# A change to a kernel

A Trainium2 kernel in Tile. Each change is traced through the code before it is run; then its result is given, and at the end why.

## The inputs

From the reference program:

~~~python
kernel_name = 'mk_flamingo_gated_d1_seqx_r2_4d1db9'
~~~

The reference program's inputs, by name, type and shape:

~~~text
x: float32 [8, 512, 512]
ctx_1024: float32 [8, 512, 512]
g_xattn: float32 [1]
g_ffn: float32 [1]
L0_xattn_Wq: float32 [512, 512]
L0_xattn_bq: float32 [512]
L0_xattn_Wk: float32 [512, 512]
L0_xattn_bk: float32 [512]
L0_xattn_Wv: float32 [512, 512]
L0_xattn_bv: float32 [512]
L0_xattn_Wo: float32 [512, 512]
L0_xattn_bo: float32 [512]
L0_ffn_Wr: float32 [512, 8]
L0_ffn_br: float32 [8]
L0_ffn_W1: float32 [8, 512, 2048]
L0_ffn_b1: float32 [8, 2048]
L0_ffn_W2: float32 [8, 2048, 512]
L0_ffn_b2: float32 [8, 512]
~~~

## The kernel

This version passes the check below. Parts that the changes do not touch are left out, as marked.

~~~python
from contextlib import ExitStack
import concourse.bass as bass
import concourse.tile as tile
from concourse import mybir
from concourse.masks import make_identity
from concourse._compat import with_exitstack
F32 = mybir.dt.float32
BF16 = mybir.dt.bfloat16
I32 = mybir.dt.int32
AF = mybir.ActivationFunctionType
ALU = mybir.AluOpType
AX = mybir.AxisListType
PSUM = bass.MemoryType.PSUM
DRAM = bass.MemoryType.DRAM
P = 128
B, S, D = 8, 512, 512
NH, HD = 16, 32
QH = P // HD
DC = D // P
TT = S // P
NT = B * TT
E, HID = 8, 2048
HC = HID // P
CAP = 615
CH = 308
C2 = 2 * CH
NST = 5
COLS = [min(P, C2 - s * P) for s in range(NST)]
BL = 32
LB = [c // DC for c in COLS]
ROWS = [P, P, P, P, 112]
SPARE = NST * P
EPS = 1e-5
SCALE = 1.0 / float(HD) ** 0.5
BITS = 30
LEVEL = 3
NC = (1 << LEVEL) - 1
NONE = 1024
@with_exitstack
def gated_block(ctx: ExitStack, tc: tile.TileContext, a: dict, out: bass.AP):
    nc = tc.nc
    const = ctx.enter_context(tc.tile_pool(name="const", bufs=1))
    keep = ctx.enter_context(tc.tile_pool(name="keep", bufs=1))
    dram = ctx.enter_context(tc.tile_pool(name="dram", bufs=1, space=DRAM))
    ident = const.tile([P, P], F32, name="ident")
    make_identity(nc, ident)
    nhalf = const.tile([P, 1], F32, name="nhalf")
    nc.gpsimd.memset(nhalf, -0.5)
    def rows_of(ap, n, name):
        t = const.tile([P, n], F32, name=name)
        nc.sync.dma_start(out=t, in_=ap.partition_broadcast(P))
        return t
    logits = keep.tile([P, NT, E], F32, name="logits")
    probs_e = keep.tile([P, NT, E], F32, name="probs_e")
    gate = keep.tile([P, NT, E], F32, name="gate")
    xn_rows = dram.tile([B * S + SPARE, D + E], F32, name="xn_rows")
# ... lines 57 to 60 left out
    br_c = const.tile([P, 1], F32, name="br_c")
    wr = const.tile([P, DC, HD], F32, name="wr")
    wr_last = const.tile([P, DC, HD], F32, name="wr_last")
    for t in (br_c, wr, wr_last):
        nc.gpsimd.memset(t, 0.0)
    def iota(name, shape, pattern, base=0, per_row=0, dt=F32):
        t = const.tile(shape, dt, name=name)
        nc.gpsimd.iota(
            t, pattern, base=base, channel_multiplier=per_row, allow_small_or_imprecise_dtypes=True
        )
        return t
# ... lines 72 to 78 left out
    behind = const.tile([P, P], BF16, name="behind")
    nc.vector.tensor_scalar(behind, lane, row_no, -1.0, ALU.is_le, ALU.mult)
    all_p = const.tile([P, P], BF16, name="all_p")
    nc.gpsimd.memset(all_p, 1.0)
    ones = const.tile([P, NT], F32, name="ones")
    nc.gpsimd.memset(ones, 1.0)
    steps = iota("steps", [P, NC], [[1, NC]], base=1, dt=I32)
    def late_loads(none):
        for j in range(TT):
            nc.sync.dma_start(out=br_c[j * HD : j * HD + E, :], in_=a["br"].rearrange("(e o) -> e o", o=1))
        for t, name in ((wr, "Wr_p"), (wr_last, "Wr")):
            nc.sync.dma_start(out=t[:, :, :E], in_=a[name].rearrange("(c p) e -> p c e", p=P))
        for s in range(NST):
            r = slice(B * S + s * P, B * S + (s + 1) * P)
            nc.sync.dma_start(out=xn_rows[r, :D], in_=none)
            nc.sync.dma_start(out=xn_rows[r, D:], in_=none[:, :E])
            nc.sync.dma_start(out=out[r, :], in_=none)
    chosen = {}
    def choose_max(pool, b):
        mx = pool.tile([P, TT], F32, tag="mx", name="mx")
        lg = logits[:, b * TT : (b + 1) * TT, :]
        nc.vector.tensor_reduce(mx, lg, AX.X, ALU.max)
        pr = probs_e[:, b * TT : (b + 1) * TT, :]
        nc.vector.tensor_tensor(pr, lg, mx.unsqueeze(2).to_broadcast([P, TT, E]), ALU.subtract)
    def choose_exp(b):
        pr = probs_e[:, b * TT : (b + 1) * TT, :]
        nc.scalar.activation(pr, pr, AF.Exp)
    def choose_probs(pool, b):
        pr = probs_e[:, b * TT : (b + 1) * TT, :]
        sm = pool.tile([P, TT], F32, tag="sm", name="sm")
        nc.vector.tensor_reduce(sm, pr, AX.X, ALU.add)
        nc.vector.reciprocal(sm, sm)
        nc.vector.tensor_tensor(pr, pr, sm.unsqueeze(2).to_broadcast([P, TT, E]), ALU.mult)
        weight = pool.tile([P, TT, E], F32, tag="weight", name="weight")
        nc.gpsimd.tensor_scalar(weight, pr, tg_f, None, ALU.mult)
        nc.sync.dma_start(
            out=xn_rows[b * S : (b + 1) * S, D:].rearrange("(j p) e -> p j e", p=P), in_=weight
        )
    def choose_largest(pool, b, k):
        shape = [P, TT, E]
        p = probs_e[:, b * TT : (b + 1) * TT, :]
        if k:
            rest = pool.tile(shape, F32, tag="rest", name="rest", bufs=2)
            nc.vector.scalar_tensor_tensor(rest, chosen[b, 0], -2.0, p, ALU.mult, ALU.add)
            p = rest
        m = pool.tile([P, TT], F32, tag="m", name="m")
        nc.vector.tensor_reduce(m, p, AX.X, ALU.max)
        oh = chosen[b, k] = pool.tile(shape, F32, tag=f"oh{k}", name=f"oh{k}")
        nc.vector.tensor_tensor(oh, p, m.unsqueeze(2).to_broadcast(shape), ALU.is_equal)
        nc.vector.scalar_tensor_tensor(
            oh, oh, -float(E), e_m8.unsqueeze(1).to_broadcast(shape), ALU.mult, ALU.add
        )
        nc.vector.tensor_reduce(m, oh, AX.X, ALU.min)
        nc.vector.tensor_tensor(
            oh, e_m16.unsqueeze(1).to_broadcast(shape), m.unsqueeze(2).to_broadcast(shape), ALU.is_equal
        )
    def choose_gates(b):
        oh0, oh1 = chosen.pop((b, 0)), chosen.pop((b, 1))
        g = gate[:, b * TT : (b + 1) * TT, :]
        nc.vector.tensor_tensor(oh0, oh0, oh1, ALU.add)
        nc.vector.tensor_tensor(g, probs_e[:, b * TT : (b + 1) * TT, :], oh0, ALU.mult)
        nc.vector.scalar_tensor_tensor(g, oh0, -1.0, g, ALU.add, ALU.add)
    with ExitStack() as at:
        wts = at.enter_context(tc.tile_pool(name="wts", bufs=1))
        acts = at.enter_context(tc.tile_pool(name="acts", bufs=2))
        probs = at.enter_context(tc.tile_pool(name="probs", bufs=2))
        small = at.enter_context(tc.tile_pool(name="small", bufs=4))
        ps_s = at.enter_context(tc.tile_pool(name="ps_s", bufs=2, space=PSUM))
        ps_t = at.enter_context(tc.tile_pool(name="ps_t", bufs=2, space=PSUM))
        ps_p = at.enter_context(tc.tile_pool(name="ps_p", bufs=1, space=PSUM))
        ps_o = at.enter_context(tc.tile_pool(name="ps_o", bufs=1, space=PSUM))
        x_in, ctx_t, xn_t, q_t, k_t, v_s, o_t = {}, {}, {}, {}, {}, {}, {}
        w = {}
        def load_w(n, first=0, end=D):
            if first == 0:
                w[n] = wts.tile([P, DC, D], F32, name=f"w{n}")
            o = slice(first, end)
            nc.sync.dma_start(
                out=w[n][:, :, o], in_=a[f"W{n}_t"][:, o].rearrange("(c p) o -> p c o", p=P)
            )
        def load_ctx(b, parts=1):
            ctx_t[b] = acts.tile([P, DC, S], F32, tag="ctx_t", name=f"ctx_t{b}")
            src = a["ctx_t"][b].rearrange("(c p) s -> p c s", p=P)
            n = DC // parts
            for i in range(parts):
                r = slice(i * n, (i + 1) * n)
                nc.sync.dma_start(out=ctx_t[b][:, r, :], in_=src[:, r, :])
        def load_x(b, j, use, of=None):
            of = of or use
            t = acts.tile([P, D], F32, tag=f"x_{of}", name=f"x_{of}", bufs=2 + of)
            nc.sync.dma_start(out=t, in_=a["x1" if use == 1 else "x"][b, j * P : (j + 1) * P, :])
            x_in[use, b, j] = t
        def load_bias(n):
            t = wts.tile([P, DC], F32, name=f"b{n}")
            nc.sync.dma_start(out=t, in_=a[f"b{n}_t"])
            return t
        stat = {}
        def norm_stats(key, src):
            mv = small.tile([P, 2], F32, name="mv")
            st = small.tile([P, 6], F32, name="bnst")
            nc.vector.bn_stats(st, src)
            nc.vector.bn_aggr(mv, st)
            rstd = small.tile([P, 1], F32, name="rstd")
            nc.vector.tensor_scalar(rstd, mv[:, 1:2], EPS, None, ALU.add)
            nc.gpsimd.tensor_tensor(rstd, rstd, nhalf, ALU.pow)
            stat[key] = (src, mv, rstd)
        def norm_apply(key, to=None):
            src, mv, rstd = stat.pop(key)
            xn, of = src, src
            if to is not None:
                xn, of = to, src.rearrange("p (g k) -> p g k", g=DC)
            nc.vector.tensor_scalar(xn, of, mv[:, 0:1], rstd, ALU.subtract, ALU.mult)
            return xn
        pair_of, laid_n = {}, {}
        def apply_part(key, k, j):
            if j % 2 == 0:
                pair_of[k] = probs.tile([P, DC, 2, P], F32, tag="xn_q", name="xn_q", bufs=1)
            to = pair_of[k][:, :, j % 2, :]
            norm_apply(key, to)
            return to
        def lay(of, tag, bufs):
            to = probs.tile([P, DC, 2, P], F32, tag=tag, name=tag, bufs=bufs)
            for g in range(DC):
                nc.sync.dma_start(
                    out=to[g * BL : (g + 1) * BL].rearrange("p q h k -> p (q h k)"),
                    in_=of[:, g].rearrange("p h k -> p (h k)"),
                )
            return to
        def turn_squares(to, of):
            nc.vector.transpose(
                to.rearrange("p c (q j) -> p q c j", q=DC), of.rearrange("p q (c i) -> p q c i", c=DC)
            )
        def turned(src):
            pt = ps_t.tile([P, DC, P], F32, tag="pt", name="pt")
            for c in range(DC):
                nc.tensor.transpose(pt[:, c, :], src[:, c * P : (c + 1) * P], ident)
            return pt
        rows_n = {}
        def ln1_stats(b, j):
            norm_stats((1, b, j), x_in.pop((1, b, j)))
        def ln1_apply(b, j):
            key = (1, b, j)
            if b == 0:
                rows_n[key] = norm_apply(key)
                return
            apply_part(key, (1, b), j)
            if j % 2:
                laid_n[1, b] = lay(pair_of.pop((1, b)), "laid_n", 1)
        def ln1_turn(b, j):
            if j == 0:
                xn_t[b] = acts.tile([P, DC, S], F32, tag="xn_t", name=f"xn_t{b}")
            if b == 0:
                pt = turned(rows_n.pop((1, b, j)))
                nc.scalar.copy(xn_t[b][:, :, cols(j)], pt)
                return
            laid = laid_n.pop((1, b))
            for h in range(2):
                turn_squares(xn_t[b][:, :, cols(j + h)], laid[:, :, h])
        def ln2_stats(b, j):
            norm_stats((2, b, j), x_in[2, b, j])
        def ln2_apply(b, j):
            key, k = (2, b, j), (2, b)
            r = slice((b * TT + j) * P, (b * TT + j + 1) * P)
            x = x_in.pop(key)
            if b == B - 1:
                xn = acts.tile([P, D], F32, tag="x_1", name="xn", bufs=3)
                rows_n[key] = xn
                xn = norm_apply(key, xn.rearrange("p (g k) -> p g k", g=DC))
            else:
                xn = apply_part(key, k, j)
                if j % 2:
                    laid_n[k] = lay(pair_of.pop(k), "laid_n", 1)
            nc.sync.dma_start(out=out[r, :], in_=x)
            nc.sync.dma_start(out=xn_rows[r, :D].rearrange("p (g k) -> p g k", g=DC), in_=xn)
        def ln2_turn(b, j):
            if j == 0:
                rows_n[3, b] = probs.tile([P, DC, TT, P], F32, tag="xn2_t", name="xn2_t", bufs=1)
            if b == B - 1:
                pt = turned(rows_n.pop((2, b, j)))
                nc.scalar.copy(rows_n[3, b][:, :, j, :], pt)
                return
            laid = laid_n.pop((2, b))
            for h in range(2):
                turn_squares(rows_n[3, b][:, :, j + h, :], laid[:, :, h])
        def route(b):
            xt = rows_n.pop((3, b))
            pl = ps_o.tile([P, S], F32, tag="po", name="pl")[:, :P]
            for c in range(DC):
                for j in range(TT):
                    nc.tensor.matmul(
                        pl[j * HD : (j + 1) * HD, :],
                        lhsT=(wr_last if b == B - 1 else wr)[:, c, :],
                        rhs=xt[:, c, j, :],
                        start=(c == 0),
                        stop=(c == DC - 1),
                    )
            lt = small.tile([P, P], F32, name="lt", bufs=1)
            to = lt
            if b < B - 1:
                to, pl = lt.rearrange("p (j q) -> p q j", q=DC), pl.rearrange("p (q j) -> p q j", q=DC)
            nc.scalar.activation(to, pl, AF.Identity, bias=br_c)
            rows_n[4, b] = lt
        def route_turn(b):
            pl = ps_o.tile([P, S], F32, tag="po", name="pl_t")[:, :P]
            nc.tensor.transpose(pl, rows_n.pop((4, b)), ident)
            nc.vector.tensor_copy(
                logits[:, b * TT : (b + 1) * TT, :], pl.rearrange("p (j e) -> p j e", j=TT)[:, :, :E]
            )
        def group(lhs, rhs, ps=None):
            if ps is None:
                ps = ps_p.tile([P, S], F32, tag="pj", name="pj")
            for ic in range(DC):
                nc.tensor.matmul(ps, lhsT=lhs(ic), rhs=rhs(ic), start=(ic == 0), stop=(ic == DC - 1))
            return ps
        def cols(i):
            return slice(i * P, (i + 1) * P)
        def proj_q(b, c, ps=None):
            ps = group(lambda ic: w["q"][:, ic, cols(c)], lambda ic: xn_t[b][:, ic, :], ps)
            q_t[b, c] = acts.tile([P, S], F32, tag="q_t", name="q_t")
            nc.scalar.activation(q_t[b, c], ps, AF.Identity, bias=bq[:, c : c + 1], scale=SCALE)
        def proj_k(b, c, ps=None):
            ps = group(lambda ic: w["k"][:, ic, cols(c)], lambda ic: ctx_t[b][:, ic, :], ps)
            k_t[b, c] = acts.tile([P, S], F32, tag="k_t", name="k_t")
            nc.scalar.activation(
                k_t[b, c].rearrange("p (g c i) -> p c g i", g=DC, c=DC),
                ps.rearrange("p (c g i) -> p c g i", g=DC, c=DC),
                AF.Identity,
                bias=bk[:, c : c + 1],
            )
        def proj_v(b, j, ps=None):
            if j == 0:
                v_s[b] = acts.tile([P, TT, D], F32, tag="v_s", name=f"v_s{b}")
            ps = group(lambda ic: ctx_t[b][:, ic, cols(j)], lambda ic: w["v"][:, ic, :], ps)
            nc.vector.tensor_tensor(v_s[b][:, j, :], ps, bv_b, ALU.add)
        def add_bo(b, j):
            x = x_in[2, b, j]
            nc.gpsimd.tensor_tensor(x, x, bo_b, ALU.add)
        def proj_o(b, j, ps=None):
            x = x_in[2, b, j]
            ps = group(lambda ic: o_t[b][:, ic, cols(j)], lambda ic: w["o"][:, ic, :], ps)
            nc.vector.scalar_tensor_tensor(x, ps, tg_x, x, ALU.mult, ALU.add)
        p_sb, laid_p, p_t, sums = {}, {}, {}, {}
        def scores(u):
            b, c, qc = u
            if qc == 0:
                sums[b, c] = small.tile([P, TT, QH], F32, name="sums", bufs=2)
            ps = [ps_s.tile([P, 2, S], F32, tag="s", name="s") for _ in range(2)]
            for i in range(QH):
                r = slice(i * HD, (i + 1) * HD)
                nc.tensor.matmul(
                    ps[i // 2][:, i % 2, :],
                    lhsT=q_t[b, c][r, cols(qc)],
                    rhs=k_t[b, c][r, :],
                    start=True,
                    stop=True,
                )
            nm = small.tile([P, QH], F32, name="nm")
            for i in (1, 0):
                nc.vector.tensor_reduce(nm[:, 2 * i : 2 * i + 2], ps[i], AX.X, ALU.max, negate=True)
            return ps, nm
        def soften(u, ps, nm):
            b, c, qc = u
            by_part = probs.tile([P, DC, 2, P], F32, tag="by_part", name="by_part")
            p_sb[u] = probs.tile([P, 2, S], F32, tag="pr", name="pr")
            for i in (2, 3, 0, 1):
                of = ps[i // 2][:, i % 2, :]
                if i < 2:
                    to = p_sb[u][:, i, :].rearrange("p (c g k) -> p g c k", c=DC, g=DC)
                    of = of.rearrange("p (g c k) -> p g c k", c=DC, g=DC)
                else:
                    to, of = by_part[:, :, i - 2, :], of.rearrange("p (g k) -> p g k", g=DC)
                nc.scalar.activation(
                    to, of, AF.Exp, bias=nm[:, i : i + 1], accum_out=sums[b, c][:, qc, i : i + 1]
                )
            laid_p[u] = lay(by_part, "laid_p", 2)
        def turn_heads(u):
            b, c, qc = u
            if qc == 0:
                p_t[b, c] = [
                    probs.tile([P, TT, S], F32, tag=f"p_t{i}", name=f"p_t{i}", bufs=1) for i in range(QH)
                ]
            pr = p_sb.pop(u)
            for i in range(2):
                pt = turned(pr[:, i, :])
                nc.scalar.copy(
                    p_t[b, c][i][:, :, cols(qc)].rearrange("p c (q j) -> p c q j", q=DC),
                    pt.rearrange("p c (j q) -> p c q j", q=DC),
                )
        def turn_laid_heads(u):
            b, c, qc = u
            laid = laid_p.pop(u)
            for i in range(2, QH):
                turn_squares(p_t[b, c][i][:, :, cols(qc)], laid[:, :, i - 2])
        def weighted(b, c):
            if c == 0:
                o_t[b] = acts.tile([P, DC, S], F32, tag="o_t", name=f"o_t{b}")
            rc = small.tile([P, TT, QH], F32, name="rc", bufs=2)
            nc.vector.reciprocal(rc, sums.pop((b, c)))
            wide = small.tile([P, TT, QH, HD], F32, name="wide", bufs=1)
            nc.gpsimd.tensor_copy(wide, rc.unsqueeze(3).to_broadcast([P, TT, QH, HD]))
            po = ps_o.tile([P, S], F32, tag="po", name="po")
            pts = p_t.pop((b, c))
            for kc in range(TT):
                for i in range(QH):
                    h = QH * c + i
                    nc.tensor.matmul(
                        po[i * HD : (i + 1) * HD, :],
                        lhsT=v_s[b][:, kc, h * HD : (h + 1) * HD],
                        rhs=pts[i][:, kc, :],
                        start=(kc == 0),
                        stop=(kc == TT - 1),
                    )
            return po, wide
        def divide(b, c, po, wide):
            pt = ps_t.tile([P, TT, P], F32, tag="pt", name="pt_r")
            for qc in range(TT):
                nc.tensor.transpose(pt[:, qc, :], wide[:, qc, :, :].rearrange("p h d -> p (h d)"), ident)
            over = probs.tile([P, S], F32, tag="over", name="over", bufs=1)
            nc.scalar.copy(
                over.rearrange("p (t q j) -> p t q j", t=TT, q=DC),
                pt.rearrange("p t (j q) -> p t q j", q=DC),
            )
            nc.vector.tensor_tensor(o_t[b][:, c, :], po, over, ALU.mult)
        pre, main, more, late = {}, {}, {}, {}
        def put(table, b, t, f, *args):
            n = b * DC * TT + t
            assert n < B * DC * TT
            table.setdefault(n, []).append((f, *args))
        def put_ln2(b, b_at, project, apply, turn, when):
            for j in range(TT):
                put(more, b_at, project[j] - 4, add_bo, b, j)
                put(main, b_at, project[j], proj_o, b, j)
                put(pre, b_at, project[j] + 1, ln2_stats, b, j)
                put(pre, b_at, apply[j], ln2_apply, b, j)
            for k in range(2):
                put(late, b_at, turn[k], ln2_turn, b, 2 * k)
            put(more, b_at, when[0], route, b)
            put(more, b_at, when[1], route_turn, b)
            put(pre, b_at, when[2], choose_max, small, b)
            put(more, b_at, when[2], choose_exp, b)
            put(pre, b_at, when[3], choose_probs, small, b)
            if len(when) > 4:
                put(pre, b_at, when[4], choose_largest, small, b, 0)
                put(pre, b_at, when[5], choose_largest, small, b, 1)
                put(pre, b_at, when[6], choose_gates, b)
        for b in range(B):
            for c in range(DC):
                t = c * TT
                if b * DC + c + 1 < B * DC:
                    put(main, b, t, proj_q, *divmod(b * DC + c + 1, DC))
                    put(main, b, t + 1, proj_k, *divmod(b * DC + c + 1, DC))
                if b + 1 < B:
                    put(main, b, t + 2, proj_v, b + 1, c)
            if b + 1 < B:
                if b:
                    when = (19, 21, 22, 23, 25, 26, 27)
                    put_ln2(b - 1, b, (3, 7, 11, 15), (9, 10, 16, 17), (11, 18), when)
                for j, (at_stats, at_apply) in enumerate(((1, 3), (2, 4), (4, 6), (6, 7))):
                    put(pre, b, at_stats, ln1_stats, b + 1, j)
                    put(pre, b, at_apply, ln1_apply, b + 1, j)
                    if j % 2:
                        put(late, b, at_apply + 1, ln1_turn, b + 1, j - 1)
        put_ln2(B - 2, B - 1, (2, 3, 6, 7), (4, 5, 8, 9), (6, 10), (11, 13, 14, 15))
        def loads(b, c, qc):
            if (c, qc) == (2, 2) and b + 2 < B:
                load_ctx(b + 2, DC)
            if (b, c, qc) == (B - 1, 0, 2):
                load_x(b - 1, 2, 2)
                load_x(b - 1, 3, 2)
            if (c, qc) == (1, 0) and b + 1 < B:
                load_x(b + 1, 3, 1)
            if qc == 0:
                if b + 1 < B and c == 0:
                    load_x(b + 1, 2, 1)
                if b + 2 < B and c == 3:
                    for j in range(2):
                        load_x(b + 2, j, 1)
                if c == DC - 1:
                    load_x(b, 0, 2)
                    if b == B - 2:
                        load_x(b, 1, 2)
                elif 0 < b < B - 1:
                    load_x(b - 1, c + 1, 2)
        with tc.manual_schedule():
# ... lines 463 to 466 left out
            bv_b = wts.tile([P, D], F32, name="bv_b")
# ... lines 468 to 478 left out
            bo_b = wts.tile([P, D], F32, name="bo_b")
            nc.sync.dma_start(out=bo_b, in_=a["bo"].partition_broadcast(P))
            none = acts.tile([P, D], F32, tag="x_2", name="none", bufs=4)
# ... lines 482 to 484 left out
            def other():
                return ps_o.tile([P, S], F32, tag="po", name="pj_o")
# ... lines 487 to 493 left out
            ln1_stats(0, 3)
            ln1_apply(0, 2)
            proj_v(0, 1)
            ln1_turn(0, 0)
            ln1_apply(0, 3)
            for j in range(1, TT):
                ln1_turn(0, j)
            proj_q(0, 0, other())
            units = [(b, c, qc) for b in range(B) for c in range(DC) for qc in range(TT)]
            soften(units[0], *scores(units[0]))
            proj_v(0, 2)
            proj_v(0, 3, other())
            nc.gpsimd.tensor_scalar(bo_b, bo_b, tg_x, None, ALU.mult)
            for n, u in enumerate(units):
                b, c, qc = u
                loads(b, c, qc)
                nxt = units[n + 1] if n + 1 < len(units) else None
                if nxt:
                    ps, nm = scores(nxt)
                for f, *args in pre.pop(n, ()):
                    f(*args)
                if n and qc == 0:
                    out_of = units[n - 1][:2]
                    po_wide = weighted(*out_of)
                turn_heads(u)
                if nxt:
                    soften(nxt, ps, nm)
                for f, *args in main.pop(n, ()):
                    f(*args)
                if n and qc == 0:
                    divide(*out_of, *po_wide)
                for f, *args in more.pop(n, ()):
                    f(*args)
                turn_laid_heads(u)
                for f, *args in late.pop(n, ()):
                    f(*args)
            last = B - 1
            for j in range(1, TT):
                load_x(last, j, 2)
            for j in range(TT):
                add_bo(last, j)
            divide(last, DC - 1, *weighted(last, DC - 1))
            choose_largest(small, last - 1, 0)
            choose_largest(small, last - 1, 1)
            choose_gates(last - 1)
            assert not pre and not main and not more and not late
            banks = [ps_s.tile([P, 2, S], F32, tag="s", name="s_o")[:, 0, :] for _ in range(2)]
            banks.append(ps_p.tile([P, S], F32, tag="pj", name="pj"))
            banks.append(ps_o.tile([P, S], F32, tag="po", name="po"))
            def project(j):
                proj_o(last, j, banks[j])
                ln2_stats(last, j)
                ln2_apply(last, j)
            project(0)
            project(1)
            project(2)
            ln2_turn(last, 0)
            project(3)
            for j in range(1, TT):
                ln2_turn(last, j)
            route(last)
            route_turn(last)
# ... lines 556 to 561 left out
            nc.scalar.activation(small.tile([P, 1], F32, name="idle"), tg_f, AF.Silu)
    rt = ctx.enter_context(tc.tile_pool(name="rt", bufs=1))
    hot = ctx.enter_context(tc.tile_pool(name="hot", bufs=2))
    wp = ctx.enter_context(tc.tile_pool(name="wp", bufs=1))
    ps_h = ctx.enter_context(tc.tile_pool(name="ps_h", bufs=6, space=PSUM))
    ps_x = ctx.enter_context(tc.tile_pool(name="ps_x", bufs=2, space=PSUM))
    tt, stt, ts = nc.vector.tensor_tensor, nc.vector.scalar_tensor_tensor, nc.vector.tensor_scalar
    tt_g = nc.gpsimd.tensor_tensor
    def rtile(name, shape, dt=F32):
        return rt.tile(shape, dt, name=name)
# ... lines 572 to 575 left out
    NP = HC // 2
    def sums_of(a11, a12, a21, a22, s1, s2, s4):
        tt_g(s1, a21, a22, ALU.add)
        tt_g(s2, s1, a11, ALU.subtract)
        tt_g(a21, a11, a21, ALU.subtract)
        tt_g(s4, a12, s2, ALU.subtract)
    w1, s1w = {}, {}
    def load_w1(e, i):
        t = wp.tile([P, DC, 2, P], F32, tag="w1", name="w1", bufs=4)
        for g in range(2):
            c0 = (i + g * NP) * P
            nc.sync.dma_start(
                out=t[:, :, g, :], in_=a["W1"][e, :, c0 : c0 + P].rearrange("(c p) h -> p c h", p=P)
            )
        w1[e, i] = t
    def sum_w1(e, i):
        t = w1[e, i]
        s = wp.tile([P, 3, 2, P], F32, tag="s1w", name="s1w", bufs=2)
        sums_of(t[:, 0:2, 0, :], t[:, 2:4, 0, :], t[:, 0:2, 1, :], t[:, 2:4, 1, :], s[:, 0], s[:, 1], s[:, 2])
        s1w[e, i] = s
    w2, s2w = {}, {}
    def load_w2(e, m, k, g, bufs):
        t = wp.tile([P, NP, P], F32, tag=f"w2_{k}{g}", name=f"w2_{k}{g}", bufs=bufs)
        r, c0 = slice(k * NP * P, (k + 1) * NP * P), (m + g * DC // 2) * P
        nc.sync.dma_start(out=t, in_=a["W2"][e, r, c0 : c0 + P].rearrange("(c p) d -> p c d", p=P))
        w2[e, m, k, g] = t
    def sum_w2(e, m):
        a = [w2[e, m, k, g] for g in range(2) for k in range(2)]
        s2w[e, m] = [wp.tile([P, NP, P], F32, tag=f"s2w{i}", name=f"s2w{i}") for i in range(3)]
        for i in range(0, NP, 2):
            sums_of(*(t[:, i : i + 2] for t in (*a, *s2w[e, m])))
    slots = rtile("slots", [P, E, NST], I32)
    found = {}
    def candidates(e):
        thr = hot.tile([P, 1], I32, tag="thr", name="thr", bufs=4)
        nc.vector.memset(thr, 0)
        cand = hot.tile([P, NC], I32, tag="cand", name="cand")
        ts(cand, steps, BITS - LEVEL, None, ALU.logical_shift_left)
        found[e] = (BITS - LEVEL, thr, cand, None)
        count(e)
    def count(e):
        shift, thr, cand, _ = found[e]
        mask = hot.tile([P, NC, NT], BF16, tag="mask", name="mask")
# ... lines 619 to 624 left out
        cnt = hot.tile([P, NC], BF16, tag="cnt", name="cnt")
# ... lines 626 to 628 left out
    def narrow(e):
        shift, thr, _, cnt = found[e]
        ps = ps_x.tile([P, NC], F32, tag="x", name="cnt_ps")
        nc.tensor.matmul(ps, lhsT=all_p, rhs=cnt, start=True, stop=True)
        if shift:
            ahead = hot.tile([P, NC], I32, tag="ahead", name="ahead")
            ts(ahead, steps, shift - LEVEL, None, ALU.logical_shift_left)
            tt(ahead, ahead, thr.to_broadcast([P, NC]), ALU.bitwise_or)
        reach = hot.tile([P, NC], F32, tag="reach", name="reach")
        part = hot.tile([P, 1], F32, tag="part", name="part")
        ts(reach, ps, float(CAP), None, ALU.is_ge, ALU.add, accum_out=part)
        bits = hot.tile([P, 1], I32, tag="bits", name="bits")
        ts(bits, part, float(1 << shift), None, ALU.mult)
        if shift:
            cand = hot.tile([P, NC], I32, tag="cand", name="cand")
            tt(cand, ahead, bits.to_broadcast([P, NC]), ALU.bitwise_or)
        nxt = hot.tile([P, 1], I32, tag="thr", name="thr", bufs=4)
# ... lines 646 to 651 left out
    def above(e):
        thr = found[e].bitcast(F32)
        kept[e] = hot.tile([P, 2, NT], BF16, tag="kept", name="kept")
        ts(kept[e][:, 0], gate[:, :, e], thr, None, ALU.is_gt)
        ts(kept[e][:, 1], gate[:, :, e], thr, None, ALU.is_equal)
    def places(e):
        k = kept.pop(e)
        flat = k.rearrange("p i u -> p (i u)")
        ps = ps_x.tile([P, 2, 2, NT], F32, tag="x", name="rank_ps")
        nc.tensor.matmul(ps[:, 0].rearrange("p i u -> p (i u)"), lhsT=all_p, rhs=flat, start=True, stop=True)
        nc.tensor.matmul(ps[:, 1].rearrange("p i u -> p (i u)"), lhsT=behind, rhs=flat, start=True, stop=True)
        run = hot.tile([P, 2, NT], F32, tag="run", name="run")
        for i in range(2):
            nc.vector.tensor_tensor_scan(run[:, i], ones, ps[:, 0, i], 0.0, ALU.mult, ALU.add)
        n = hot.tile([P, 2], F32, tag="n", name="n")
# ... lines 667 to 669 left out
        place = hot.tile([P, 2, NT], F32, tag="place", name="place")
# ... lines 671 to 673 left out
        pos = hot.tile([P, NT], I32, tag="pos", name="pos")
        stt(pos, place[:, 0], float(NONE), place[:, 1], ALU.add, ALU.add)
        hl = hi_lo[e] = hot.tile([P, 2, NT], I32, tag="hi_lo", name="hi_lo")
# ... lines 677 to 680 left out
    def one_hot(e, g):
        u0 = g * step
        if g == 0:
            bt = by_tile[e] = hot.tile([P, 3, NT, NST], BF16, tag="by_tile", name="by_tile")
# ... lines 685 to 693 left out
        by_lane[e, g] = hot.tile([P, step, P], BF16, tag="by_lane", name="by_lane")
# ... lines 695 to 700 left out
    def slot_tokens(e, g):
        u0 = g * step
        if g == 0:
            slot_ps[e] = ps_h.tile([P, 3, NST], F32, tag="ps", name="slot_ps")
# ... lines 705 to 713 left out
        if g == 3:
            at = hot.tile([P, 3, NST], F32, tag="at", name="at")
            nc.vector.tensor_copy(at, ps)
            tok = hot.tile([P, NST], F32, tag="tok", name="tok")
# ... lines 718 to 724 left out
    def gather(e):
        xg[e] = []
        for s in range(NST):
            t = ex.tile([P, D + E], F32, tag="xg", name="xg", bufs=NST)
            nc.gpsimd.indirect_dma_start(
                out=t,
                out_offset=None,
                in_=xn_rows[:, :],
                in_offset=bass.IndirectOffsetOnAxis(ap=slots[:, e, s : s + 1], axis=0),
            )
            xg[e].append(t)
    laid, rows_out = {}, {}
    def lay_in(e, s):
        t = laid[e, s] = ex.tile([P, D], F32, tag="laid", name="laid", bufs=3)
        for g in range(DC):
            nc.sync.dma_start(out=t[g * BL : (g + 1) * BL, :], in_=xg[e][s][:, g * P : (g + 1) * P])
    def turn_laid(e, s):
        if s == 0:
            xg_t[e] = ex.tile([P, DC, C2 + DC * 2], F32, tag="xg_t", name="xg_t")
            gates[e] = ex.tile([P, NST], F32, tag="gates", name="gates", bufs=2)
# ... lines 745 to 753 left out
    def lay_out(e, s):
        t = ex.tile([P, D], F32, tag="laid", name="laid", bufs=3)
        to = t.rearrange("p (q c i) -> p q c i", q=DC, c=DC)
# ... lines 757 to 763 left out
        rows_out[e, s] = ex.tile([P, D], F32, tag="eo", name="eo", bufs=3)
# ... lines 765 to 770 left out
    def in_order(e):
        for to, of in ((last_gates, gates[e]), (last_slots, slots[:, e, :])):
            for s, n in ((slice(0, NST - 1), BL), (slice(NST - 1, NST), LB[-1])):
                for q in range(DC):
                    nc.sync.dma_start(out=to[q * n : (q + 1) * n, s], in_=of[q : n * DC : DC, s])
            r = slice(COLS[-1], ROWS[-1])
            nc.sync.dma_start(out=to[r, NST - 1 :], in_=of[r, NST - 1 :])
    def put_laid(e, s):
        m = ROWS[s]
        eo = rows_out.pop((e, s))
        nc.scalar.activation(eo[:m, :], eo[:m, :], AF.Copy, scale=gates[e][:m, s : s + 1])
        put(e, s, eo, slots[:, e, :])
    def turn(e, s):
        if s == 0:
            xg_t[e] = ex.tile([P, DC, C2 + DC * 2], F32, tag="xg_t", name="xg_t")
            gates[e] = ex.tile([P, NST], F32, tag="gates", name="gates", bufs=2)
        t, m = xg[e][s], COLS[s]
        pt = ps_x.tile([P, DC, P], F32, tag="x", name="pt_x")
# ... lines 789 to 791 left out
        to = xg_t[e][:, :, s * P : s * P + m].rearrange("p c (q j) -> p c q j", q=DC)
# ... lines 793 to 797 left out
    def sums_t(b11, b12, b21, b22, t1, t2, t4):
        tt(t1, b12, b11, ALU.subtract)
        tt(t2, b22, t1, ALU.subtract)
        tt(b12, b22, b12, ALU.subtract)
        tt(t4, b21, t2, ALU.subtract)
    def sum_x(e):
        x = xg_t[e]
        t = tg[e] = ex.tile([P, 3, 2, CH], F32, tag="tg", name="tg")
        sums_t(x[:, 0:2, lhalf], x[:, 0:2, rhalf], x[:, 2:4, lhalf], x[:, 2:4, rhalf], t[:, 0], t[:, 1], t[:, 2])
    def product(lhs, rhs, ps=None, middle=None):
        onto = ps is not None
        if not onto:
            ps = ps_h.tile([P, CH], F32, tag="ps", name="ps")
        n = len(lhs)
        for k in range(n):
            if middle and k == n // 2:
                middle()
            nc.tensor.matmul(
                ps,
                lhsT=lhs[k],
                rhs=rhs[k],
                start=(k == 0 and not onto),
                stop=(k == n - 1),
                skip_group_check=onto,
            )
        return ps
    def temp(name, bufs=2):
        return ex.tile([P, CH], F32, tag=name, name=name, bufs=bufs)
    def up(e, i, hook):
# ... lines 827 to 831 left out
        def silu(q, g, src):
            hh[q, i] = ex.tile([P, CH], F32, tag=f"h{q}_{i}", name=f"h{q}_{i}")
            j = e * HC + i + g * NP
            nc.scalar.activation(hh[q, i], src, AF.Silu, bias=b1[:, j : j + 1])
# ... lines 836 to 841 left out
        def go_on():
            silu("11", 0, c11)
            hook(1)
# ... lines 845 to 847 left out
        def third():
            return product([s[:, 2, k, :] for k in k0], [x[:, k, rhalf] for k in k1])
        def fifth():
            return product([s[:, 0, k, :] for k in k0], [t[:, 0, k, :] for k in k0])
# ... lines 852 to 855 left out
        u2 = temp("u2")
        nc.scalar.copy(u2, p1)
        if not first:
            go_on()
            p5 = fifth()
# ... lines 861 to 863 left out
        u3 = temp("u3")
        nc.scalar.copy(u3, p1)
        c22 = temp("c", 3)
        tt(c22, p5, u3, ALU.add)
        silu("22", 1, c22)
        if not first:
            p3 = third()
        c12 = temp("c", 3)
        tt(c12, p3, v, ALU.add)
        silu("12", 0, c12)
        hook(3)
        product([w[:, k, 1, :] for k in k1], [t[:, 2, k, :] for k in k0], p1)
        silu("21", 1, p1)
    def sum_h(e, i):
        hh = h[e]
        for q in ("t1", "t2", "t4"):
            hh[q, i] = ex.tile([P, CH], F32, tag=f"h{q}_{i}", name=f"h{q}_{i}")
        sums_t(*(hh[q, i] for q in ("11", "12", "21", "22", "t1", "t2", "t4")))
    def down(e, m, hook):
        hh = h[e]
        if m == 0:
            o = o_t[e] = ex.tile([P, DC, NST * P], F32, tag="o_t", name="o_t")
# ... lines 886 to 891 left out
        more = nxt[0] < E
        done = []
        def middle():
            hook(len(done) - 0.5)
        def prod(lhs, q, ps=None, part=middle):
            ps = product([lhs[:, i, :] for i in range(NP)], [hh[q, i] for i in range(NP)], ps, part)
            done.append(q)
            return ps
        def load(k, g, bufs):
            if more:
                load_w2(*nxt, k, g, bufs)
# ... lines 903 to 926 left out
        def third(part=middle):
            p3 = prod(s4, "22", None, part)
            stt(o[:, m, rhalf], p3, bias[0], v, ALU.add, ALU.add)
# ... lines 930 to 941 left out
    def put_rows(e, s):
        m = ROWS[s]
        pt = ps_x.tile([P, D], F32, tag="x", name="pt_o")
        for c in range(DC):
            nc.tensor.transpose(pt[:m, c * P : (c + 1) * P], o_t[e][:, c, s * P : s * P + m], ident)
        eo = ex.tile([P, D], F32, tag="eo", name="eo", bufs=3)
# ... lines 948 to 953 left out
        put(e, s, eo, last_slots)
    def put(e, s, eo, to):
        m = ROWS[s]
        put = nc.gpsimd.indirect_dma_start(
            out=out[:, :],
            out_offset=bass.IndirectOffsetOnAxis(ap=to[:m, s : s + 1], axis=0),
            in_=eo[:m, :],
            in_offset=None,
            compute_op=ALU.add,
        ).ins
        if e == E - 1:
            for other in scattered:
                tc.declare_no_dep(put, other, reason="other rows")
            scattered.append(put)
    with tc.manual_schedule():
# ... lines 969 to 973 left out
        ex = ctx.enter_context(tc.tile_pool(name="ex", bufs=1))
# ... lines 975 to 985 left out
        idle = ps_h.tile([P, P], F32, tag="ps", name="idle")
        def busy(n):
            for _ in range(n):
                nc.tensor.matmul(idle, lhsT=ident, rhs=ident, start=True, stop=True)
# ... lines 990 to 994 left out
        def routing(e):
            yield lambda: candidates(e)
            for _ in range(BITS // LEVEL - 1):
                yield lambda: narrow(e)
            yield lambda: (narrow(e), above(e))
            yield lambda: places(e)
            for g in range(4):
                yield lambda g=g: (one_hot(e, g), g and slot_tokens(e, g - 1))
            yield lambda: (slot_tokens(e, 3), gather(e))
        left = [step for e in range(1, E) for step in routing(e)]
        def route_on():
            if left:
                left.pop(0)()
        for e in range(E):
            def in_up(i, n):
                if n == 3:
                    if e and 0 < i <= NST:
                        put_laid(e - 1, i - 1)
                    if e == 0 or i > 1:
                        route_on()
                    return
                if e == 0 and i in (2, 4, 6):
                    route_on()
                if i and i < NP:
                    sum_h(e, i - 1)
                if i + 3 < NP:
                    load_w1(e, i + 3)
                if 0 < i < NP - 1:
                    sum_w1(e, i + 1)
                if e and i < NST:
                    lay_out(e - 1, i)
                if e == 0 and i == 0:
                    turn(0, 3)
                    turn(0, 4)
                    sum_x(0)
                    sum_w1(0, 1)
                if e == 0 and i == 5:
                    sum_w2(0, 0)
                if e == E - 1 and i == NP - 1:
                    in_order(e)
# ... lines 1035 to 1066 left out
def kernel(**inputs):
# ... lines 1068 to 1071 left out
    def chunks(v, axis, *parts):
        a, b = v.shape[:axis], v.shape[axis + 1 :]
        return v.reshape(*a, *parts, *b).swapaxes(axis, axis + 1).reshape(v.shape)
# ... lines 1075 to 1100 left out
    aps = {
        k.removeprefix("in_"): nc.dram_tensor(k, v.shape, mybir.dt.from_np(v.dtype), kind="ExternalInput").ap()
        for k, v in arrays.items()
    }
    out = nc.dram_tensor("out_x", (B * S + SPARE, D), F32, kind="ExternalOutput").ap()
# ... lines 1106 to 1110 left out
~~~

## The check

Each version is built for the chip and then run in the instruction-level simulator with its race detector on. The run must end, and the outputs must be finite and agree with the reference within bounds. A version can fail by a data race, a semaphore race, a deadlock, NaN or inf, wrong values, a read of memory that it has not written, or a refusal by the build. The simulator fills memory that was never written with NaN and refuses most reads of bytes that still belong to an earlier tile. Tile gives a tile its slot at its first write; tiles of one tag take their slots in the order in which the code first writes them, while other ready work may be reordered; a deadlock over slots is found when the kernel is built. The race detector takes semaphore waits and drains, with what follows from them, as order. Queue order serves between TensorE's matmuls and transposes, except in the row-tile case below; on another engine it does not order a compute instruction's write after an earlier compute instruction's read, whatever the distance. It also counts as data races, when nothing orders them, two engines on one PSUM bank and 32-partition quadrant, reads included; two matmuls from different row tiles of one tiling mode into one bank and quadrant; and two Pool instructions in which different Q7 cores both read or both write the same 16 partitions, the cores being counted from each operand's start partition. A wait on an engine's compute instruction covers its earlier compute instructions. Most reads of SBUF or PSUM bytes last written under another tensor's name are refused, padding included.

## Change 1, to the kernel above

~~~diff
--- before.py
+++ after.py
@@ -182,20 +182,19 @@
             nc.vector.tensor_scalar(rstd, mv[:, 1:2], EPS, None, ALU.add)
             nc.gpsimd.tensor_tensor(rstd, rstd, nhalf, ALU.pow)
             stat[key] = (src, mv, rstd)
-        def norm_apply(key, to=None):
+        def norm_apply(key, to=None, engine=nc.vector):
             src, mv, rstd = stat.pop(key)
             xn, of = src, src
             if to is not None:
                 xn, of = to, src.rearrange("p (g k) -> p g k", g=DC)
-            nc.vector.tensor_scalar(xn, of, mv[:, 0:1], rstd, ALU.subtract, ALU.mult)
+            engine.tensor_scalar(xn, of, mv[:, 0:1], rstd, ALU.subtract, ALU.mult)
             return xn
         pair_of, laid_n = {}, {}
-        def apply_part(key, k, j):
-            if j % 2 == 0:
-                pair_of[k] = probs.tile([P, DC, 2, P], F32, tag="xn_q", name="xn_q", bufs=1)
-            to = pair_of[k][:, :, j % 2, :]
-            norm_apply(key, to)
-            return to
+        def apply_pair(kind, b, k):
+            of = pair_of[kind, b] = probs.tile([P, DC, 2, P], F32, tag="xn_q", name="xn_q", bufs=1)
+            for h in range(2):
+                norm_apply((kind, b, 2 * k + h), of[:, :, h, :], nc.gpsimd)
+            laid_n[kind, b] = lay(of, "laid_n", 1)
         def lay(of, tag, bufs):
             to = probs.tile([P, DC, 2, P], F32, tag=tag, name=tag, bufs=bufs)
             for g in range(DC):
@@ -217,49 +216,38 @@
         def ln1_stats(b, j):
             norm_stats((1, b, j), x_in.pop((1, b, j)))
         def ln1_apply(b, j):
-            key = (1, b, j)
-            if b == 0:
-                rows_n[key] = norm_apply(key)
-                return
-            apply_part(key, (1, b), j)
-            if j % 2:
-                laid_n[1, b] = lay(pair_of.pop((1, b)), "laid_n", 1)
+            rows_n[1, b, j] = norm_apply((1, b, j))
         def ln1_turn(b, j):
             if j == 0:
                 xn_t[b] = acts.tile([P, DC, S], F32, tag="xn_t", name=f"xn_t{b}")
+            to = xn_t[b][:, :, cols(j)]
             if b == 0:
-                pt = turned(rows_n.pop((1, b, j)))
-                nc.scalar.copy(xn_t[b][:, :, cols(j)], pt)
-                return
-            laid = laid_n.pop((1, b))
-            for h in range(2):
-                turn_squares(xn_t[b][:, :, cols(j + h)], laid[:, :, h])
+                nc.scalar.copy(to, turned(rows_n.pop((1, b, j))))
+            else:
+                turn_squares(to, laid_n[1, b][:, :, j % 2])
         def ln2_stats(b, j):
             norm_stats((2, b, j), x_in[2, b, j])
+        def store(b, j, xn):
+            r = slice((b * TT + j) * P, (b * TT + j + 1) * P)
+            nc.sync.dma_start(out=out[r, :], in_=x_in.pop((2, b, j)))
+            nc.sync.dma_start(out=xn_rows[r, :D].rearrange("p (g k) -> p g k", g=DC), in_=xn)
+        def ln2_pair(b, k):
+            apply_pair(2, b, k)
+            for h in range(2):
+                store(b, 2 * k + h, pair_of[2, b][:, :, h, :])
         def ln2_apply(b, j):
-            key, k = (2, b, j), (2, b)
-            r = slice((b * TT + j) * P, (b * TT + j + 1) * P)
-            x = x_in.pop(key)
-            if b == B - 1:
-                xn = acts.tile([P, D], F32, tag="x_1", name="xn", bufs=3)
-                rows_n[key] = xn
-                xn = norm_apply(key, xn.rearrange("p (g k) -> p g k", g=DC))
-            else:
-                xn = apply_part(key, k, j)
-                if j % 2:
-                    laid_n[k] = lay(pair_of.pop(k), "laid_n", 1)
-            nc.sync.dma_start(out=out[r, :], in_=x)
-            nc.sync.dma_start(out=xn_rows[r, :D].rearrange("p (g k) -> p g k", g=DC), in_=xn)
+            xn = rows_n[2, b, j] = acts.tile([P, D], F32, tag="x_1", name="xn", bufs=3)
+            to = xn.rearrange("p (g k) -> p g k", g=DC)
+            norm_apply((2, b, j), to)
+            store(b, j, to)
         def ln2_turn(b, j):
             if j == 0:
                 rows_n[3, b] = probs.tile([P, DC, TT, P], F32, tag="xn2_t", name="xn2_t", bufs=1)
+            to = rows_n[3, b][:, :, j, :]
             if b == B - 1:
-                pt = turned(rows_n.pop((2, b, j)))
-                nc.scalar.copy(rows_n[3, b][:, :, j, :], pt)
-                return
-            laid = laid_n.pop((2, b))
-            for h in range(2):
-                turn_squares(rows_n[3, b][:, :, j + h, :], laid[:, :, h])
+                nc.scalar.copy(to, turned(rows_n.pop((2, b, j))))
+            else:
+                turn_squares(to, laid_n[2, b][:, :, j % 2])
         def route(b):
             xt = rows_n.pop((3, b))
             pl = ps_o.tile([P, S], F32, tag="po", name="pl")[:, :P]
@@ -389,7 +377,7 @@
                         stop=(kc == TT - 1),
                     )
             return po, wide
-        def divide(b, c, po, wide):
+        def turn_sums(b, c, wide):
             pt = ps_t.tile([P, TT, P], F32, tag="pt", name="pt_r")
             for qc in range(TT):
                 nc.tensor.transpose(pt[:, qc, :], wide[:, qc, :, :].rearrange("p h d -> p (h d)"), ident)
@@ -398,20 +386,22 @@
                 over.rearrange("p (t q j) -> p t q j", t=TT, q=DC),
                 pt.rearrange("p t (j q) -> p t q j", q=DC),
             )
+            return over
+        def divide(b, c, po, over):
             nc.vector.tensor_tensor(o_t[b][:, c, :], po, over, ALU.mult)
-        pre, main, more, late = {}, {}, {}, {}
+        pre, main, more = {}, {}, {}
         def put(table, b, t, f, *args):
             n = b * DC * TT + t
             assert n < B * DC * TT
             table.setdefault(n, []).append((f, *args))
-        def put_ln2(b, b_at, project, apply, turn, when):
+        def put_ln2(b, b_at, project, stats, pair, turn, when):
             for j in range(TT):
                 put(more, b_at, project[j] - 4, add_bo, b, j)
                 put(main, b_at, project[j], proj_o, b, j)
-                put(pre, b_at, project[j] + 1, ln2_stats, b, j)
-                put(pre, b_at, apply[j], ln2_apply, b, j)
+                put(pre, b_at, stats[j], ln2_stats, b, j)
+                put(pre, b_at, turn[j], ln2_turn, b, j)
             for k in range(2):
-                put(late, b_at, turn[k], ln2_turn, b, 2 * k)
+                put(more, b_at, pair[k], ln2_pair, b, k)
             put(more, b_at, when[0], route, b)
             put(more, b_at, when[1], route_turn, b)
             put(pre, b_at, when[2], choose_max, small, b)
@@ -431,14 +421,21 @@
                     put(main, b, t + 2, proj_v, b + 1, c)
             if b + 1 < B:
                 if b:
-                    when = (19, 21, 22, 23, 25, 26, 27)
-                    put_ln2(b - 1, b, (3, 7, 11, 15), (9, 10, 16, 17), (11, 18), when)
-                for j, (at_stats, at_apply) in enumerate(((1, 3), (2, 4), (4, 6), (6, 7))):
+                    put_ln2(
+                        b - 1,
+                        b,
+                        (3, 7, 11, 15),
+                        (8, 9, 13, 16),
+                        (11, 16),
+                        (13, 14, 18, 19),
+                        (21, 23, 24, 25, 26, 27, 28),
+                    )
+                for j, (at_stats, at_turn) in enumerate(((1, 5), (2, 6), (4, 9), (7, 10))):
                     put(pre, b, at_stats, ln1_stats, b + 1, j)
-                    put(pre, b, at_apply, ln1_apply, b + 1, j)
-                    if j % 2:
-                        put(late, b, at_apply + 1, ln1_turn, b + 1, j - 1)
-        put_ln2(B - 2, B - 1, (2, 3, 6, 7), (4, 5, 8, 9), (6, 10), (11, 13, 14, 15))
+                    put(pre, b, at_turn, ln1_turn, b + 1, j)
+                for k, t in enumerate((3, 7)):
+                    put(more, b, t, apply_pair, 1, b + 1, k)
+        put_ln2(B - 2, B - 1, (2, 3, 6, 7), (3, 4, 7, 8), (4, 8), (6, 7, 10, 11), (11, 13, 14, 15))
         def loads(b, c, qc):
             if (c, qc) == (2, 2) and b + 2 < B:
                 load_ctx(b + 2, DC)
@@ -504,39 +501,42 @@
             proj_v(0, 2)
             proj_v(0, 3, other())
             nc.gpsimd.tensor_scalar(bo_b, bo_b, tg_x, None, ALU.mult)
+            ready = None
             for n, u in enumerate(units):
                 b, c, qc = u
                 loads(b, c, qc)
                 nxt = units[n + 1] if n + 1 < len(units) else None
                 if nxt:
                     ps, nm = scores(nxt)
+                if ready:
+                    divide(*ready)
+                    ready = None
                 for f, *args in pre.pop(n, ()):
                     f(*args)
                 if n and qc == 0:
                     out_of = units[n - 1][:2]
-                    po_wide = weighted(*out_of)
+                    po, wide = weighted(*out_of)
                 turn_heads(u)
                 if nxt:
                     soften(nxt, ps, nm)
                 for f, *args in main.pop(n, ()):
                     f(*args)
                 if n and qc == 0:
-                    divide(*out_of, *po_wide)
+                    ready = *out_of, po, turn_sums(*out_of, wide)
                 for f, *args in more.pop(n, ()):
                     f(*args)
                 turn_laid_heads(u)
-                for f, *args in late.pop(n, ()):
-                    f(*args)
             last = B - 1
             for j in range(1, TT):
                 load_x(last, j, 2)
             for j in range(TT):
                 add_bo(last, j)
-            divide(last, DC - 1, *weighted(last, DC - 1))
+            po, wide = weighted(last, DC - 1)
+            divide(last, DC - 1, po, turn_sums(last, DC - 1, wide))
             choose_largest(small, last - 1, 0)
             choose_largest(small, last - 1, 1)
             choose_gates(last - 1)
-            assert not pre and not main and not more and not late
+            assert not pre and not main and not more
             banks = [ps_s.tile([P, 2, S], F32, tag="s", name="s_o")[:, 0, :] for _ in range(2)]
             banks.append(ps_p.tile([P, S], F32, tag="pj", name="pj"))
             banks.append(ps_o.tile([P, S], F32, tag="po", name="po"))
@@ -863,6 +863,7 @@
         product([w[:, k, 1, :] for k in k0], [x[:, k, rhalf] for k in k0], p1)
         u3 = temp("u3")
         nc.scalar.copy(u3, p1)
+        hook(2)
         c22 = temp("c", 3)
         tt(c22, p5, u3, ALU.add)
         silu("22", 1, c22)
@@ -1007,9 +1008,11 @@
                 left.pop(0)()
         for e in range(E):
             def in_up(i, n):
-                if n == 3:
+                if n == 2:
                     if e and 0 < i <= NST:
                         put_laid(e - 1, i - 1)
+                    return
+                if n == 3:
                     if e == 0 or i > 1:
                         route_on()
                     return
~~~

### Trace

1. Hunks in diff order.
 - `norm_apply` gains `engine`, default `nc.vector`.
 - `apply_part` becomes `apply_pair`: tags "xn_q" and "laid_n" (one slot each), two Pool `tensor_scalar` calls, then `lay`.
 - `ln1_apply`, `ln1_turn`, `ln2_apply` and `ln2_turn` are rewritten per tile `j`. `store` and `ln2_pair` are new, writing `out` and `xn_rows`.
 - `divide` is split: `turn_sums` (tags "pt", "over") and a Vector multiply that reads "po" and "over".
 - The `late` table goes, and the times of stats, pair, turn and route change.
 - The unit loop runs `divide` one unit later through `ready`.
 - `up` gains `hook(2)`, and `in_up` moves `put_laid` from n == 3 to n == 2.

2. Do names resolve? `apply_part` was called only by `ln1_apply` and `ln2_apply`, both rewritten. `late` is gone from `put_ln2`, the loop and the assert. `lay` is defined after `apply_pair` but is looked up at call time. `ready = *out_of, po, turn_sums(*out_of, wide)` gives (b, c, po, over), which is the signature `divide(b, c, po, over)`. Names are sound.

3. Is the Pool `tensor_scalar` legal? Its input is `src` viewed as [P, 4, 128], its output is `of[:, :, h, :]`, and its scalars are `mv[:, 0:1]` and `rstd`. All are F32 in SBUF, so the rule that GpSimd has no PSUM port (the Trainium skill, PSUM page) is respected. All operands start at partition 0, so each Q7 core stays on its own 16 partitions. `rstd` is written by Pool `pow` and then read by Pool; it is a tracked tile, and core k reads only what core k wrote. `mv` comes from Vector `bn_aggr` and needs a cross-engine wait, which a tracked tile gets.

4. "laid_n" has one slot: is an old tile read after a new one is first written? Within a unit the order is pre, turn_heads, main, more. For a middle b:
 - `apply_pair(1, b+1, 0)` in more at t=3, turns in pre at 5 and 6;
 - pair 1 in more at 7, turns in pre at 9 and 10;
 - `ln2_pair(b-1, 0)` in more at 11, turns at 13 and 14;
 - `ln2_pair(b-1, 1)` in more at 16, turns at 18 and 19.
 Turn 19 is t=3 of b+1 in pre, and the next `apply_pair` is in more of that unit, so it comes after. The tightest place closes because pre comes before more.

5. Same slot at the end. For b=6 the times are pairs at n=107 and 112, turns at 109, 110, 114, 115. `ln2_pair(6, 0)` is at 112+4=116 with turns at 118 and 119; `ln2_pair(6, 1)` is at 120 with turns at 122 and 123. For b=0 only 3, 5, 6, 7, 9, 10 exist. No overlap. The dictionary entry `laid_n[kind, b]` is overwritten only after turns 0 and 1, so `j % 2` selects the right half. "xn_q" is read by `lay` and `store` right after its writes, before any later pair.

6. Are stats ready before each pair? LN1 stats are in pre at 1, 2 for the pair at 3, and at 4, 7 for the pair at 7 (pre 7 before more 7). LN2: `proj_o` in main at 3, 7, 11, 15; stats in pre at 8, 9, 13, 16; pairs at 11 and 16. At 16 the stats run in pre and the pair in more. For batch 6 in b=7: projections at 2, 3, 6, 7, stats at 3, 4, 7, 8, pairs at 4 and 8. Two sets of `mv`/`rstd` are live at most, against four buffers.

7. Input tiles "x_1", three slots: x0 and x1 load at t=-4, x2 at 0, x3 at 4. x3 takes the slot of x0, whose last read is now in more 3; `loads` of unit 4 comes later. At 12 the next x0 and x1 take the slots of x1 (read at 3) and x2 (read at 7). At 16 x2 takes the slot of x3 (read at 7). No circular wait.

8. "x_2", four slots: (b-1,0) at -4, (b-1,1) at 0, (b-1,2) at 4, (b-1,3) at 8. At 12 (b,0) reuses (b-1,0), stored in more 11. At b=6, t=12 also loads (6,1) over (5,1), stored by the same pair at 11. At b=7, t=2 (6,2) and (6,3) reuse (5,2) and (5,3), stored at n=112; the load is at 114. The order holds by one unit or more. `add_bo` at project-4 is unchanged, and each load precedes it (x3 at 8, add at 11).

9. The later `divide`: does anything take "po" (one buffer) between `weighted` at n (qc=0) and `divide` at n+1? Main uses "pj". `route` is in more at 21, which is t=5 of the next batch; `route_turn` is in more at 23, t=7. At unit 5 `divide` runs before pre, thus before `route`. For batch 6, `route` at 11 precedes `weighted` at 12, and `route_turn` at 13 follows the `divide` at the head of 13. The old time 19/21/22 has gone with it. "over" has one buffer: written at n, read at n+1, written again at n+4.

10. Is `o_t` complete before `proj_o`? Column c=3 of a batch is weighted at t=0 of the next and divided at t=1. The first `proj_o` is in main 3, and in main 2 for batch 6. Both come later. The last batch calls `divide` directly after `turn_sums`. `ready` is set last at n=124 and used at 125, so nothing is left over.

11. Routing chain: "xn2_t" has one buffer. Turn 0 of a batch is at 13, while the route of the previous batch is at 21, t=5, earlier. For batch 6, turn 0 is in pre at 118 and `route(5)` in more at 117, so the read is issued first. `choose_max` at 24 follows `route_turn` at 23. Then exp in more 24, probs in pre 25, largest 26 and 27, gates 28 (n=124 for batch 5, below 128). Batch 6: 123, 125, 126, 127. Both fit the assert.

12. `xn_t[b+1]` is first written in pre 5 and completed in pre 10; `proj_q(b+1, 0)` is in main 12. `xn_t[b-1]`, in the reused slot, was last read during batch b-2 or b-1. This closes.

13. Final batch: `ln2_apply` allocates "x_1" with three buffers, and the fourth follows `ln2_turn(last, 0)`, as the printed `project` sequence shows. Batch 0 still uses `ln1_apply` with Vector and the PE turn.

14. MoE hook: could n == 2 already be in use? Any n other than 3 ran the load and sum body, so a second such hook would have repeated `load_w1` and `sum_h`; lines 827-831 and 836-863 are partly left out. The new branch returns for n == 2. `put_laid(e-1, i-1)` at i reads `rows_out` made by `lay_out(e-1, i-1)` at n=1 of i-1, issued earlier. "eo" has three buffers; at most two are live there. The put still precedes `route_on` at n == 3, so scatter and gather order is unchanged. `lay_out` is partly left out, but its tile is tracked.

15. Forecast. The riskiest new accesses are the single "laid_n" slot at unit t=3 and the delayed `po` read. The first closes because turns run in pre and pairs in more; the second because `divide(*ready)` stands before pre and `route` now sits at 21. No printed line yields a fault, so a pass is expected, with the left-out lines as the remaining doubt.

Verdict before the run: it passes the check (chance of passing: 88 in 100).

### Result

The version passed the check. It also gave the right result on a Trainium2 chip.

## Why change 1 passed

A near version deadlocked:

~~~text
DeadlockException: Deadlock detected!
Tile pl_2335 (needed by I-2336, InstMatmult from kernel.py::256) is waiting for a slot of tag 'po' of pool 'ps_o' (bufs=1); all of that tag's slots are held by po_2277.
If the tiles on a line above must be live at the same time, raise bufs= for their tag or give some of them another tag.
  line 1109, in kernel: with tile.TileContext(nc) as tc:
~~~

From that version to this one:

~~~diff
--- before.py
+++ after.py
@@ -429,5 +429,5 @@
                         (11, 16),
                         (13, 14, 18, 19),
-                        (20, 22, 23, 24, 26, 27, 28),
+                        (21, 23, 24, 25, 26, 27, 28),
                     )
                 for j, (at_stats, at_turn) in enumerate(((1, 5), (2, 6), (4, 9), (7, 10))):
~~~

`ps_o` has one "po" slot, shared by `weighted`, `route` and `route_turn`. The change widens the time `weighted` holds it: `po` is allocated when `qc == 0`, but its last reader, `divide(*ready)`, is issued at the head of the next unit. Anything taking "po" from `main` or `more` of a `qc == 0` unit would therefore come between them.

The near version did that. `put(more, b_at, when[0], route, b)` with 20 places `route` in unit 4 of the following batch, where 4 mod 4 is 0. The message has `pl_2335`, needed by a matmult, waiting for the slot held by `po_2277`. That `po` is most likely the one whose `divide` is issued only at unit 5, behind `route`. The code shows one slot and this order; the message confirms the cycle.

In this version `(21, 23, 24, 25, 26, 27, 28)` puts `route` in unit 5, after that unit's `divide`, and `route_turn` in unit 7, before `weighted` at unit 8. For batch 6, `route` at n=123 precedes `weighted` at 124, and `route_turn` at 125 follows the `divide` at the head of 125. The old time 19 was safe too: it was unit 3, and there `divide` ran inside the same unit as `weighted`.

The trace in hindsight. The forecast was right, and step 9 decided it: it asked whether anything takes "po" between `weighted` and the delayed `divide`, and closed this with `route` at 21, t=5. The near run confirms that this was the exposed place.



Step 14 rests partly on left-out lines: parts of `up` and of the body of `lay_out`. Steps 4, 5, 7 and 8 recount correctly, including pairs at n=107, 112, 116 and 120. The pass, in the simulator and on the chip, settles the doubt about the moved `put_laid` and the one-slot "laid_n" for this version.

To carry over. When a change delays the last reader of a one-slot PSUM tile to a later unit of a hand-scheduled loop, convert every scheduled time of the tag's other users to its unit and check that none is first written between that tile's first write and its delayed reader.
